# A change to a kernel

A Trainium2 kernel in raw Bass. Each change is traced through the code before it is run; then its result is given, and at the end why.

## The inputs

From the reference program:

~~~python
kernel_name = 'mk_macaron_d1_jaxref_r8_54efab'
_drawn_inputs = setup_inputs
def setup_inputs(seed: int=0):
    np.random.seed(seed)
    _w = jnp.asarray
    def _L0_attn_setup():
        import jax, jax.numpy as jnp
        import numpy as np
        B, S, D, H = (2, 256, 128, 16)
        HD = D // H
        def _rope_cos_sin(seq_len, head_dim, base=10000.0):
            i = jnp.arange(head_dim // 2, dtype=jnp.float32)
            theta = base ** (-2.0 * i / head_dim)
            m = jnp.arange(seq_len, dtype=jnp.float32)
            ang = jnp.outer(m, theta)
            return (jnp.cos(ang), jnp.sin(ang))
        def _apply_rope(x, cos, sin):
            xr = x[..., 0::2]
            xi = x[..., 1::2]
            c = cos[None, :, None, :]
            s = sin[None, :, None, :]
            out_r = xr * c - xi * s
            out_i = xr * s + xi * c
            return jnp.stack([out_r, out_i], axis=-1).reshape(x.shape)
        key = jax.random.key(seed)
        ks = jax.random.split(key, 7)
        sc = 1.0 / np.sqrt(D)
        return {'x': jax.random.normal(ks[0], (B, S, D), dtype=jnp.float32), 'wq_w': jax.random.normal(ks[1], (D, D), dtype=jnp.float32) * sc, 'wq_b': jax.random.normal(ks[2], (D,), dtype=jnp.float32) * 0.01, 'wk_w': jax.random.normal(ks[3], (D, D), dtype=jnp.float32) * sc, 'wk_b': jax.random.normal(ks[4], (D,), dtype=jnp.float32) * 0.01, 'wv_w': jax.random.normal(ks[5], (D, D), dtype=jnp.float32) * sc, 'wv_b': jax.random.normal(ks[6], (D,), dtype=jnp.float32) * 0.01}
    _L0_attn_in = _L0_attn_setup()
    def _L0_ffn_setup():
        import jax, jax.numpy as jnp
        import numpy as np
        key = jax.random.key(seed)
        k1, k2, k3, k4 = jax.random.split(key, 4)
        B, T, M = (4, 256, 128)
        E, F = (16, 512)
        x = jax.random.normal(k1, (B, T, M), dtype=jnp.float32) * 0.02
        Wg = jax.random.normal(k2, (M, E), dtype=jnp.float32) * 0.02
        w1 = jax.random.normal(k3, (E, M, F), dtype=jnp.float32) * 0.02
        w2 = jax.random.normal(k4, (E, F, M), dtype=jnp.float32) * 0.02
        return {'x': x, 'Wg': Wg, 'w1': w1, 'w2': w2}
    _L0_ffn_in = _L0_ffn_setup()
    _d = {'L0_attn_x': _L0_attn_in['x'], 'L0_attn_wq_w': _L0_attn_in['wq_w'], 'L0_attn_wq_b': _L0_attn_in['wq_b'], 'L0_attn_wk_w': _L0_attn_in['wk_w'], 'L0_attn_wk_b': _L0_attn_in['wk_b'], 'L0_attn_wv_w': _L0_attn_in['wv_w'], 'L0_attn_wv_b': _L0_attn_in['wv_b'], 'L0_ffn_Wg': _L0_ffn_in['Wg'], 'L0_ffn_w1': _L0_ffn_in['w1'], 'L0_ffn_w2': _L0_ffn_in['w2']}
    _x0 = _d['L0_attn_x']
    _d['L0_attn_x'] = jax.random.normal(jax.random.fold_in(jax.random.key(seed), 1), (8, 512, 128), dtype=_x0.dtype)
    del _x0
    return _d
def setup_inputs(seed=0):
    import zlib
    import numpy as np
    out = dict(_drawn_inputs(seed))
    spreads = {}
    factors = {'L0_attn_wq_b': 8.0,
     'L0_attn_wk_b': 8.0,
     'L0_attn_wv_b': 5.327,
     'L0_ffn_Wg': 8.0,
     'L0_ffn_w1': 8.0,
     'L0_ffn_w2': 8.0}
    for name, (base, spread) in spreads.items():
        noise = np.random.default_rng([zlib.crc32(name.encode()), seed]).standard_normal(out[name].shape)
        drawn = base * np.exp(spread * noise) if base else spread * noise
        out[name] = jnp.asarray(drawn.astype(out[name].dtype))
    for name, factor in factors.items():
        out[name] = (out[name] * factor).astype(out[name].dtype)
    return out
~~~

## The kernel

This version passes the check below. Parts that the changes do not touch are left out, as marked.

~~~python
from contextlib import ExitStack
import concourse.bass as bass
from concourse import mybir
ALU = mybir.AluOpType
ACT = mybir.ActivationFunctionType
AX = mybir.AxisListType
F32 = mybir.dt.float32
BF16 = mybir.dt.bfloat16
I32 = mybir.dt.int32
U32 = mybir.dt.uint32
P = 128
BATCH, SEQ, D = 8, 512, 128
TOKENS = BATCH * SEQ
TT = SEQ // P
EXPERTS, HID = 16, 512
# ... lines 16 to 19 left out
EPS = 1e-5
NOWHERE = 1 << 20
UNROLL = 4
class Steps:
    def __init__(self, eng, sem, start=0):
        self.eng, self.sem, self.start, self.n = eng, sem, start, 0
    def did(self, instruction):
        instruction.then_inc(self.sem, 1)
        self.n += 1
    def settle(self):
        self.eng.wait_ge(self.sem, self.start + self.n)
ROUTE_STEPS = 15
STAGES = 2
TILES = TOKENS // P
GROUP = 8
GROUPS = TILES // GROUP
TABLE = 2
# ... lines 37 to 47 stand in the diff
ALL_QUADS = BATCH * QUADS
PREPARED = 6
def macaron_block_kernel(nc, x, wq_t, wk_t, wv_t, qk_bias, v_bias, wg, w1, w2, rope, identity, count_mats,
                         expert_iota, token_number, out):
    SCALE = 1.0 / float(HEAD_DIM) ** 0.5
    with ExitStack() as ctx:
        def sb(name, shape, dt):
            return ctx.enter_context(nc.sbuf_tensor(name, shape, dt))
        def sem(name):
            return ctx.enter_context(nc.semaphore(name))
        y_rows = nc.dram_tensor("y_rows", (TOKENS + 1, D), F32).ap()
        slots = nc.dram_tensor("slots", (TOKENS, ROW), F32).ap()
        ident = sb("ident", [P, P], F32)
# ... lines 61 to 74 left out
        minus_half = sb("minus_half", [P, TT], F32)
# ... lines 76 to 80 left out
        first = sb("first", [P, TT], F32)
# ... lines 82 to 105 left out
        weight_of = sb("weight_of", [P, TILES], F32)
# ... lines 107 to 110 left out
        y_row_of = sb("y_row_of", [P, TILES], I32)
# ... lines 112 to 126 left out
        psum = ctx.enter_context(nc.psum_tensor("psum", [P, 8, 512], F32))
        consts_loaded = sem("consts_loaded")
        weights_loaded = sem("weights_loaded")
        w2_loaded = [sem(f"w2_loaded{c}") for c in range(EXPERTS // UNROLL)]
        x_loaded = [sem(f"x_loaded{g}") for g in range(GROUPS)]
        empty_ready = sem("empty_ready")
        slots_cleared = sem("slots_cleared")
        no_row_written = sem("no_row_written")
# ... lines 135 to 154 left out
        weights_ready = sem("weights_ready")
# ... lines 156 to 164 left out
        y_row_ready = sem("y_row_ready")
        slots_gathered = [sem(f"slots_gathered{k}") for k in range(UNROLL)]
        y_written = [sem(f"y_written{k}") for k in range(UNROLL)]
# ... lines 168 to 197 left out
        bias_sb = sb("bias_sb", [P, 4], F32)
        v_bias_sb = sb("v_bias_sb", [P, D], F32)
        rope_sb = sb("rope_sb", [P, 2, SEQ], F32)
        x1_rows = sb("x1_rows", [P, 4, TT, D], F32)
        prep_y = sb("prep_y", [P, 2, TT, D], F32)
        prep_stats = sb("prep_stats", [P, TT, 6], F32)
        prep_moments = sb("prep_moments", [P, TT, 2], F32)
        prep_spread = sb("prep_spread", [P, TT], F32)
        prep_rstd = sb("prep_rstd", [P, TT], F32)
        prep_xn = sb("prep_xn", [P, TT, D], F32)
        prep_xn_t = sb("prep_xn_t", [P, SEQ], F32)
        proj = sb("proj", [P, 4, SEQ], F32)
        turned = sb("turned", [P, 2, SEQ], F32)
        parts = sb("parts", [P, 2, 3, SEQ], BF16)
        v_flat = sb("v_flat", [P, 3, TT, D], F32)
        v_ring = sb("v_ring", [P, QUADS, TT, 4, 32], F32)
        q_ring = sb("q_ring", [P, QUADS, 2, SEQ], BF16)
        k_ring = sb("k_ring", [P, QUADS, 2, SEQ], BF16)
        ident_bf = sb("ident_bf", [P, P], BF16)
        neg_max = sb("neg_max", [P, 2, 2, UNITS], F32)
        shift_rest = sb("shift_rest", [P, 2, UNITS], F32)
        shift_parts = sb("shift_parts", [P, 2, 2, SHIFTS, UNITS], BF16)
        shift_t = sb("shift_t", [2 * SHIFTS * UNITS, P], BF16)
        probs = sb("probs", [P, TT, 4, SEQ], F32)
        out_t = sb("out_t", [P, SEQ], F32)
# ... lines 223 to 225 left out
        x_t = [probs[:, 2, 2 * s:2 * s + 2, :].rearrange("p a c -> p (a c)") for s in range(2)]
        marks = [probs[:, 3, 2 * s:2 * s + 2, :].rearrange("p a c -> p (a c)").bitcast(BF16)
                 .rearrange("p (t c) -> p t c", c=CAP) for s in range(2)]
# ... lines 229 to 234 stand in the diff
        prep_moments_ready = sem("prep_moments_ready")
        prep_rstd_ready = sem("prep_rstd_ready")
        prep_xn_ready = sem("prep_xn_ready")
        v_filled = sem("v_filled")
        ring_cleared = sem("ring_cleared")
        rope_step = sem("rope_step")
        roped = sem("roped")
        first_part_ready = sem("first_part_ready")
        rest_ready = sem("rest_ready")
        second_part_ready = sem("second_part_ready")
        parts_ready = sem("parts_ready")
        parts_written = [sem(f"parts_written{c}") for c in range(2)]
        quad_loaded = [sem(f"quad_loaded{g}") for g in range(QUADS)]
        shift_loaded = sem("shift_loaded")
# ... lines 249 to 253 left out
        shift_kept = sem("shift_kept")
        scores_placed = sem("scores_placed")
        scores_used = sem("scores_used")
        prep_placed = sem("prep_placed")
        prep_kept = sem("prep_kept")
# ... lines 259 to 288 left out
        def invert_group(pool, g):
            pool.wait_ge(all_moments_ready, g + 1)
            nc.gpsimd.tensor_tensor(all_rstd[:, group_tiles(g)], all_spread[:, group_tiles(g)], all_minus_half[:, :],
                                    ALU.pow).then_inc(all_rstd_ready, 1)
# ... lines 293 to 314 left out
        def choose_group(dve, steps, g):
# ... lines 316 to 321 left out
            nc.vector.tensor_tensor(below_of, logits, group_top[:, :].unsqueeze(2).broadcast_to([P, GROUP, EXPERTS]),
                                    ALU.subtract).then_inc(all_below_ready, 1)
# ... lines 324 to 336 left out
        def count_group(pe, g):
            bank, first = 4 + g % 2, GROUP * EXPERTS
# ... lines 339 to 351 left out
        def place_group(dve, steps, g):
# ... lines 353 to 359 left out
            nc.vector.tensor_tensor(carry[:, :], total, carry[:, :], ALU.add).then_inc(carried, 1)
# ... lines 361 to 386 left out
        def weigh_group(dve, g):
            dve.wait_ge(all_exp_ready, g + 1)
            nc.vector.tensor_reduce(group_sum[:, :], group_exp[:, :, :], AX.X, ALU.add).then_inc(sums_read, 1)
# ... lines 390 to 392 left out
            nc.vector.tensor_scalar(weight_of[:, group_tiles(g)], group_sum[:, :], 0.5, None, ALU.mult
                                    ).then_inc(weights_ready, 1)
# ... lines 395 to 404 left out
        def find_y_rows(pool, g):
# ... lines 406 to 410 left out
            nc.gpsimd.tensor_scalar(group_over[:, :], all_loc[:, tiles], float(CAP), float(2 * NO_ROW),
                                    ALU.is_ge, ALU.mult).then_inc(row_step, 1)
            pool.wait_ge(row_step, 4 * g + 2)
            nc.gpsimd.tensor_tensor(group_base[:, :], group_base[:, :], all_loc[:, tiles], ALU.add).then_inc(row_step, 1)
            pool.wait_ge(row_step, 4 * g + 3)
            nc.gpsimd.tensor_tensor(group_base[:, :], group_base[:, :], group_over[:, :], ALU.add).then_inc(row_step, 1)
# ... lines 417 to 641 left out
        def keep_slots_turned(act, n, k):
            act.wait_ge(slot_xn_t_placed, n + 1)
            nc.scalar.copy(slot_xn_t[:, k % 2, :], psum[:, k % 2, 0:CAP]).then_inc(slot_xn_t_ready, 1)
# ... lines 645 to 650 left out
        def scatter_rows(pool, n):
            k = n % UNROLL
            pool.wait_ge(y_used, n + 1)
            for s in range(ST):
                pool.indirect_dma_start(
# ... lines 656 to 658 left out
                    oob_is_err=False).then_inc(rows_written[k], 16)
        def write_y(sp, n):
            k = n % UNROLL
            sp.wait_ge(y_used, n + 1)
            sp.dma_start(y_rows[n * CAP:(n + 1) * CAP, :].rearrange("(s p) c -> p s c", p=P), new_rows[:, k, :, 0:D]
                         ).then_inc(y_written[k], 16)
# ... lines 665 to 689 left out
        def pe_experts(pe, layer):
            first, last = layer * EXPERTS, (layer + 1) * EXPERTS
# ... lines 692 to 698 left out
        def act_experts(act, layer):
            first, last = layer * EXPERTS, (layer + 1) * EXPERTS
# ... lines 701 to 703 left out
            for n in range(first, last):
# ... lines 705 to 710 left out
                if n == 6:
                    act.wait_ge(empty_ready, 4)
                    act.dma_start(y_rows[TOKENS:TOKENS + 1, :], empty[0:1, 0:D]).then_inc(no_row_written, 16)
                    clear_slots(act)
        def dve_experts(dve, layer):
            first, last = layer * EXPERTS, (layer + 1) * EXPERTS
# ... lines 717 to 741 left out
        RING_ORDER = ring_order()
        RING_AT = {item: at for at, item in enumerate(RING_ORDER)}
        def ring_bank(item):
            return 2 + 2 * (RING_AT[item] % 3)
        def wait_ring(pe, item):
            if RING_AT[item] >= 3:
                kind, q, j = RING_ORDER[RING_AT[item] - 3]
                pe.wait_ge(scores_used if kind == "scores" else max_used, q * UNITS + j + 1)
# ... lines 750 to 777 left out
        def bench_done(what):
            kind, n = what[:2]
            if kind == "weighed":
                return o_kept, n + 1
            if kind == "shift":
                return shift_kept, n + 1
            if kind == "sums":
                return attended_ready, n + 1
            if kind == "tokens":
                return xn_t_ready, n + 1
            if kind == "logits":
                return below_ready, n + 1
            if kind == "counts":
                return route_step, route_start(n) + 9
            return prep_kept, n * PREPARED + {"turn": 1, "project": 2 + what[-1], "v": PREPARED}[kind]
        BENCH_ORDER = bench_order()
        BENCH = dict(BENCH_ORDER)
        BENCH |= {("turn", 0): 2, ("v", 0): 7} | {("project", 0, c): 3 + c for c in range(4)}
        def wait_bench(pe, what):
            at = BENCH_ORDER.index((what, BENCH[what])) if (what, BENCH[what]) in BENCH_ORDER else 0
            for earlier, bank in reversed(BENCH_ORDER[:at]):
                if bank == BENCH[what]:
                    pe.wait_ge(*bench_done(earlier))
                    return
        def load_x1(sp, n):
            if n >= 4:
# ... lines 804 to 825 stand in the diff
        def add_first_y(dve, n):
            wait_y(dve, n)
            for t in range(TT):
                i = nc.vector.scalar_tensor_tensor(x1_rows[:, n % 4, t, :], prep_y[:, n % 2, t, :],
# ... lines 830 to 835 stand in the diff
                                    weight_of[:, n * TT:(n + 1) * TT].unsqueeze(2).broadcast_to([P, TT, D]), ALU.mult
                                    ).then_inc(y_weighed, 1)
            pool.wait_ge(y_weighed, n - 1)
            nc.gpsimd.tensor_tensor(x1_rows[:, n % 4, :, :], x1_rows[:, n % 4, :, :], prep_y[:, n % 2, :, :], ALU.add
# ... lines 840 to 865 stand in the diff
            i.then_inc(prep_xn_ready, 1)
        def prep_turn(pe, n):
            pe.wait_ge(prep_xn_ready, n + 1)
            wait_bench(pe, ("turn", n))
            for t in range(TT):
                i = nc.tensor.transpose(psum[:, BENCH["turn", n], t * P:(t + 1) * P], prep_xn[:, t, :], ident[:, :])
            i.then_inc(prep_placed, 1)
        def prep_keep_turned(act, n):
            act.wait_ge(prep_placed, n * PREPARED + 1)
            nc.scalar.copy(prep_xn_t[:, :], psum[:, BENCH["turn", n], :]).then_inc(prep_kept, 1)
        def project(pe, n, c):
            pe.wait_ge(prep_kept, n * PREPARED + 1)
            wait_bench(pe, ("project", n, c))
            w = (wq_sb, wk_sb)[c // 2][:, c % 2, :]
            nc.tensor.matmul(psum[:, BENCH["project", n, c], :], w, prep_xn_t[:, :], start=True, stop=True
                             ).then_inc(prep_placed, 1)
        def keep_projection(act, n, c):
            act.wait_ge(prep_placed, n * PREPARED + 2 + c)
            if n > 0:
                act.wait_ge(roped, (n - 1) * 2 + 1 + c // 2)
            nc.scalar.activation(proj[:, c, :], psum[:, BENCH["project", n, c], :], ACT.Identity,
                                 bias=bias_sb[:, c:c + 1]).then_inc(prep_kept, 1)
        def project_v(pe, n):
            pe.wait_ge(prep_kept, n * PREPARED + 1)
            wait_bench(pe, ("v", n))
            for t in range(TT):
                i = nc.tensor.matmul(psum[:, BENCH["v", n], t * D:(t + 1) * D], prep_xn_t[:, t * P:(t + 1) * P],
                                     wv_sb[:, :], start=True, stop=True)
            i.then_inc(prep_placed, 1)
        def keep_v(act, n):
            act.wait_ge(prep_placed, (n + 1) * PREPARED)
            if n >= 3:
                act.wait_ge(v_filled, (n - 2) * QUADS)
            nc.scalar.copy(v_flat[:, n % 3, :, :], psum[:, BENCH["v", n], :].rearrange("p (t d) -> p t d", t=TT)
                           ).then_inc(prep_kept, 1)
        def rotate(eng, unit, n, c):
            eng.wait_ge(prep_kept, n * PREPARED + 3 + 2 * c)
# ... lines 903 to 952 stand in the diff
            if q >= QUADS:
                pool.wait_ge(o_placed, q - QUADS + 1)
            nc.gpsimd.tensor_tensor(
                v_ring[:, g, :, :, 0:HEAD_DIM],
                v_flat[:, n % 3, :, 32 * g:32 * g + 32].rearrange("p t (h d) -> p t h d", h=4),
                v_bias_sb[:, 32 * g:32 * g + 32].rearrange("p (h d) -> p h d", h=4).unsqueeze(1)
                .broadcast_to([P, TT, 4, HEAD_DIM]), ALU.add).then_inc(v_filled, 1)
        def max_pair(pe, q, j):
            n, g = divmod(q, QUADS)
            pair, tile = divmod(j, TT)
            if j == 0:
                pe.wait_ge(quad_loaded[g], (n + 1) * 64)
            wait_ring(pe, ("max", q, j))
            for par in range(2):
                rows = slice(64 * par, 64 * par + ROWS)
                i = nc.tensor.matmul(psum[:, ring_bank(("max", q, j)) + par, :],
# ... lines 969 to 971 left out
        def take_max(dve, q, j):
# ... lines 973 to 975 left out
            dve.wait_ge(max_placed, q * UNITS + j + 1)
            nc.vector.tensor_reduce(neg_max[:, q % 2, :, j], psum[:, bank:bank + 2, :], AX.X, ALU.max,
                                    negate=True).then_inc(max_used, 1)
        def split_shift(pool, q):
            largest, parts_of = neg_max[:, q % 2, :, :], shift_parts[:, q % 2, :, :, :]
            pool.wait_ge(max_used, (q + 1) * UNITS)
# ... lines 982 to 990 left out
            nc.gpsimd.tensor_tensor(parts_of[:, :, 2, :], shift_rest[:, :, :], parts_of[:, :, 1, :], ALU.subtract
                                    ).then_inc(shift_ready, 1)
        def turn_shift(pe, q):
            pe.wait_ge(shift_ready, q + 1)
            wait_bench(pe, ("shift", q))
            nc.tensor.matmul(psum[0:2 * SHIFTS * UNITS, BENCH["shift", q], 0:P],
                             shift_parts[:, q % 2, :, :, :].rearrange("p a i j -> p (a i j)"), ident_bf[:, :],
                             start=True, stop=True).then_inc(shift_placed, 1)
        def keep_shift(act, q):
            act.wait_ge(shift_placed, q + 1)
# ... lines 1001 to 1012 stand in the diff
            if j == 0:
                pe.wait_ge(shift_loaded, (q + 1) * 32)
            wait_ring(pe, ("scores", q, j))
            for par in range(2):
                rows = slice(64 * par, 64 * par + ROWS + SHIFTS)
                i = nc.tensor.matmul(psum[:, ring_bank(("scores", q, j)) + par, :],
                                     k_ring[rows, g, pair, tile * P:(tile + 1) * P], q_ring[rows, g, pair, :],
                                     start=True, stop=True)
            i.then_inc(scores_placed, 1)
        def exponential(act, q, j):
            tile, pair = divmod(j, 2)
            bank = ring_bank(("scores", q, j))
            act.wait_ge(scores_placed, q * UNITS + j + 1)
            nc.scalar.activation(probs[:, tile, 2 * pair:2 * pair + 2, :], psum[:, bank:bank + 2, :], ACT.Exp, scale=SCALE
                                 ).then_inc(scores_used, 1)
        def weigh(pe, q, tile, half):
# ... lines 1029 to 1031 left out
            if half == 0:
                pe.wait_ge(scores_used, q * UNITS + 2 * tile + 2)
            columns = slice(half * (SEQ // 2), (half + 1) * (SEQ // 2))
# ... lines 1035 to 1040 left out
        def keep_sums(act, q):
            act.wait_ge(o_placed, q + 1)
            nc.scalar.copy(out_t[:, :], psum[:, BENCH["weighed", q], :]).then_inc(o_kept, 1)
# ... lines 1044 to 1050 left out
        def divide(dve, q):
# ... lines 1052 to 1056 left out
            if g == 0 and q > 0:
                dve.wait_ge(x2_ready, q // QUADS)
            nc.vector.tensor_tensor(
                attended[:, :, 32 * g:32 * g + 32].rearrange("p t (h d) -> p t h d", h=4), sums[:, :, :, 0:HEAD_DIM],
                weight[:, :, :].unsqueeze(3).broadcast_to([P, TT, 4, HEAD_DIM]), ALU.mult).then_inc(attended_ready, 1)
        def add_residual(eng, unit, b):
            s = b % 2
            eng.wait_ge(attended_ready, (b + 1) * QUADS)
            if b >= 2:
                eng.wait_ge(dispatched[s], 16 * TT * (b // 2))
            if b > 0:
                eng.wait_ge(x2_passed, b * 16)
# ... lines 1069 to 1074 left out
        def pe_batch(pe, b):
            uses = batch_bench(b)
            for g in range(QUADS):
                q = b * QUADS + g
                for j in range(UNITS):
# ... lines 1080 to 1082 left out
                    if (g, j) in uses:
                        kind, n = uses[g, j][:2]
# ... lines 1085 to 1202 left out
        attention_constants = [(wq_sb[:, :, :], wq_t), (wk_sb[:, :, :], wk_t), (wv_sb[:, :], wv_t),
                               (bias_sb[:, :], qk_bias), (v_bias_sb[:, :], v_bias.broadcast_to([P, D])),
                               (rope_sb[:, :, :], rope)]
        def load_x(sp, g):
            for half in range(2):
                first = (2 * g + half) * SEQ
                tiles = slice(g * GROUP + half * TT, g * GROUP + (half + 1) * TT)
# ... lines 1210 to 1220 left out
        def _(sp):
            for g in range(GROUPS):
# ... lines 1223 to 1225 left out
            for n in range(EXPERTS):
                load_w1(sp, n + UNROLL)
                write_y(sp, n)
                if n == 2:
                    for dst, src in attention_constants:
                        sp.dma_start(dst, src).then_inc(weights_loaded, 16)
# ... lines 1232 to 1244 stand in the diff
                sp.wait_ge(dispatched[s], 16 * TT * (BATCH // STAGES))
            for n in range(EXPERTS, EXPERTS + UNROLL):
                load_slots(sp, n)
# ... lines 1248 to 1253 left out
        def _(pool):
            nc.gpsimd.memset(all_minus_half[:, :], -0.5).then_inc(empty_ready, 1)
            nc.gpsimd.memset(minus_half[:, :], -0.5).then_inc(empty_ready, 1)
# ... lines 1257 to 1268 left out
            for g in range(GROUPS):
                fill_table_rhs(pool, g)
            pool.wait_ge(table_ready, 1)
# ... lines 1272 to 1289 stand in the diff
            scatter_tokens(pool, LAST_ROUTED, LAST_ROUTED % 2)
            pool.wait_ge(x2_passed, 16 * BATCH)
            pool_experts(pool)
        @block.vector
        def _(dve):
# ... lines 1295 to 1299 left out
            steps = Steps(dve, group_step)
            measure_group(dve, 0)
            centre_gate(dve)
            for g in range(0, GROUPS, 2):
# ... lines 1304 to 1308 left out
            nc.vector.memset(carry[:, :], 0.0).then_inc(route_step, 1)
            nc.vector.tensor_copy(ident_bf[:, :], ident[:, :])
            nc.vector.memset(k_ring[:, :, :, :], 1.0).then_inc(ring_cleared, 1)
# ... lines 1312 to 1324 stand in the diff
            attend_all(dve, dve_batch)
            divide(dve, LAST_QUAD)
            add_residual(dve, nc.vector, BATCH - 1)
            dve.wait_ge(x2_ready, BATCH)
            s = (BATCH - 1) % 2
            steps = Steps(dve, route_step, route_start(LAST_ROUTED))
            measure(dve, steps, s)
            choose(dve, steps, LAST_ROUTED, BENCH["logits", BATCH - 1])
            route(dve, steps, LAST_ROUTED, s, BENCH["counts", BATCH - 1], BATCH - 1)
            dve_experts(dve, 1)
        @block.scalar
        def _(act):
            for dst, src in routing_constants:
                act.dma_start(dst, src).then_inc(consts_loaded, 16)
            for g in range(GROUPS):
                keep_group(act, g)
# ... lines 1341 to 1352 stand in the diff
            gate_exponentials(act, LAST_ROUTED)
            act_experts(act, 1)
        @block.tensor
        def _(pe):
# ... lines 1357 to 1371 left out
            add_to_table(pe, 1)
            count_group(pe, 3)
            add_to_table(pe, 2)
# ... lines 1375 to 1390 stand in the diff
            for half in range(2):
                weigh(pe, LAST_QUAD, TT - 1, half)
# ... lines 1393 to 1395 left out
            turn_tokens(pe, LAST_ROUTED, s, BENCH["tokens", BATCH - 1])
            gate_logits(pe, LAST_ROUTED, s, BENCH["logits", BATCH - 1])
            wait_bench(pe, ("counts", BATCH - 1))
            count_places(pe, LAST_ROUTED, BENCH["counts", BATCH - 1])
            pe_experts(pe, 1)
def kernel(L0_attn_x, L0_attn_wq_w, L0_attn_wq_b, L0_attn_wk_w, L0_attn_wk_b, L0_attn_wv_w, L0_attn_wv_b,
# ... lines 1402 to 1406 left out
    quad, par, feat, pair = np.meshgrid(np.arange(QUADS), np.arange(2), np.arange(HEAD_DIM), np.arange(2),
# ... lines 1408 to 1443 left out
~~~

## The check

Each version is built for the chip and then run in the instruction-level simulator with its race detector on. The run must end, and the outputs must be finite and agree with the reference within bounds. A version can fail by a data race, a semaphore race, a deadlock, NaN or inf, wrong values, a read of memory that it has not written, or a refusal by the build. The simulator fills memory that was never written with NaN and refuses most reads of bytes that still belong to an earlier tile.

## Change 1, to the kernel above

~~~diff
--- before.py
+++ after.py
@@ -37,11 +37,13 @@
 NO_ROW = TOKENS
 HEADS, HEAD_DIM = 16, 8
 QUADS = HEADS // 4
-Q_PARTS = (0, 0, 0, 1, 1, 2)
-K_PARTS = (0, 1, 2, 0, 1, 0)
+Q_PARTS = (0, 0, 0, 1, 2, 1)
+K_PARTS = (1, 2, 0, 0, 0, 1)
 SLOTS = len(Q_PARTS)
-PART_SLOTS = (((0, 2, 1, 0), (3, 4, 1, 1), (5, 5, 1, 2)),
-              ((0, 3, 3, 0), (5, 5, 1, 0), (1, 4, 3, 1), (2, 2, 1, 2)))
+PARTS = 3
+HALF_BANKS = (0, 2)
+PART_SLOTS = (((0, 2, 1), (3, 5, 2), (4, 4, 1)),
+              ((2, 4, 1), (0, 5, 5), (1, 1, 1)))
 ROWS = SLOTS * HEAD_DIM
 SHIFTS = 3
 UNITS = 8
@@ -229,6 +231,12 @@
         qk_rows = nc.dram_tensor("qk_rows", (BATCH, 2, SLOTS, P, SEQ), BF16).ap()
         x1_loaded = [sem(f"x1_loaded{s}") for s in range(4)]
         y_gathered = [sem(f"y_gathered{s}") for s in range(2)]
+        half_gathered = [sem(f"half_gathered{h}") for h in range(2)]
+        half_step = sem("half_step")
+        half_moments_ready = sem("half_moments_ready")
+        half_rstd_ready = sem("half_rstd_ready")
+        half_xn_ready = sem("half_xn_ready")
+        half_placed = sem("half_placed")
         x1_ready = sem("x1_ready")
         y_weighed = sem("y_weighed")
         prep_stats_ready = sem("prep_stats_ready")
@@ -804,22 +812,26 @@
                 sp.wait_ge(x2_ready, n - 3)
             sp.dma_start(x1_rows[:, n % 4, :, :], x[n * SEQ:(n + 1) * SEQ, :].rearrange("(t p) d -> p t d", p=P)
                          ).then_inc(x1_loaded[n % 4], 16)
+        def gather_y_tile(pool, n, t, gathered):
+            pool.indirect_dma_start(
+                out=prep_y[:, n % 2, t, :], out_offset=None, in_=y_rows[:, :],
+                in_offset=bass.IndirectOffsetOnAxis(ap=y_row_of[:, n * TT + t:n * TT + t + 1].bitcast(U32), axis=0),
+                bounds_check=TOKENS, oob_is_err=False).then_inc(gathered, 16)
         def gather_y(pool, n):
-            if n == 0:
-                pool.wait_ge(no_row_written, 16)
-                pool.wait_ge(y_row_ready, GROUPS)
-                for k in range(UNROLL):
-                    pool.wait_ge(y_written[k], 16 * (EXPERTS // UNROLL))
             if n >= 2:
                 pool.wait_ge(x1_ready, n - 1)
             for t in range(TT):
-                pool.indirect_dma_start(
-                    out=prep_y[:, n % 2, t, :], out_offset=None, in_=y_rows[:, :],
-                    in_offset=bass.IndirectOffsetOnAxis(ap=y_row_of[:, n * TT + t:n * TT + t + 1].bitcast(U32), axis=0),
-                    bounds_check=TOKENS, oob_is_err=False).then_inc(y_gathered[n % 2], 16)
+                gather_y_tile(pool, n, t, y_gathered[n % 2])
+        def gather_first_y(pool):
+            pool.wait_ge(no_row_written, 16)
+            pool.wait_ge(y_row_ready, GROUPS)
+            for k in range(UNROLL):
+                pool.wait_ge(y_written[k], 16 * (EXPERTS // UNROLL))
+            for t in range(TT):
+                gather_y_tile(pool, 0, t, half_gathered[t // 2])
         def wait_y(eng, n):
             eng.wait_ge(x1_loaded[n % 4], 16 * (n // 4 + 1))
-            eng.wait_ge(y_gathered[n % 2], 16 * TT * (n // 2 + 1))
+            eng.wait_ge(y_gathered[n % 2], 16 * TT * (n // 2 + n % 2))
             eng.wait_ge(weights_ready, GROUPS)
             if n > 0:
                 eng.wait_ge(x1_ready, n)
@@ -830,6 +842,58 @@
                                                    weight_of[:, n * TT + t:n * TT + t + 1], x1_rows[:, n % 4, t, :],
                                                    ALU.mult, ALU.add)
             i.then_inc(x1_ready, 1)
+        def add_half(dve, h):
+            if h == 0:
+                dve.wait_ge(x1_loaded[0], 16)
+                dve.wait_ge(weights_ready, GROUPS)
+            dve.wait_ge(half_gathered[h], 16 * 2)
+            for t in (2 * h, 2 * h + 1):
+                i = nc.vector.scalar_tensor_tensor(x1_rows[:, 0, t, :], prep_y[:, 0, t, :], weight_of[:, t:t + 1],
+                                                   x1_rows[:, 0, t, :], ALU.mult, ALU.add)
+            return i
+        def measure_half(dve, steps, h):
+            tiles = (2 * h, 2 * h + 1)
+            for t in tiles:
+                i = nc.vector.bn_stats(prep_stats[:, t, :], x1_rows[:, 0, t, :])
+            steps.did(i)
+            steps.settle()
+            for t in tiles:
+                i = nc.vector.bn_aggr(prep_moments[:, t, :], prep_stats[:, t, :])
+            steps.did(i)
+            steps.settle()
+            nc.vector.tensor_scalar(prep_spread[:, 2 * h:2 * h + 2], prep_moments[:, 2 * h:2 * h + 2, 1], EPS, None,
+                                    ALU.add).then_inc(half_moments_ready, 1)
+        def invert_half(pool, h):
+            pool.wait_ge(half_moments_ready, h + 1)
+            nc.gpsimd.tensor_tensor(prep_rstd[:, 2 * h:2 * h + 2], prep_spread[:, 2 * h:2 * h + 2],
+                                    minus_half[:, 0:2], ALU.pow).then_inc(half_rstd_ready, 1)
+        def normalize_half(dve, h):
+            dve.wait_ge(half_rstd_ready, h + 1)
+            for t in (2 * h, 2 * h + 1):
+                i = nc.vector.tensor_scalar(prep_xn[:, t, :], x1_rows[:, 0, t, :], prep_moments[:, t, 0:1],
+                                            prep_rstd[:, t:t + 1], ALU.subtract, ALU.mult)
+            return i
+        def turn_half(pe, h):
+            pe.wait_ge(half_xn_ready, h + 1)
+            for t in (2 * h, 2 * h + 1):
+                i = nc.tensor.transpose(psum[:, HALF_BANKS[h], t * P:(t + 1) * P], prep_xn[:, t, :], ident[:, :])
+            return i
+        def keep_half_turned(act, h):
+            columns = slice(2 * h * P, 2 * (h + 1) * P)
+            if h == 0:
+                act.wait_ge(half_placed, 1)
+            else:
+                act.wait_ge(prep_placed, 1)
+            return nc.scalar.copy(prep_xn_t[:, columns], psum[:, HALF_BANKS[h], columns])
+        def rotate_placed(dve, c, side):
+            at = 2 * c + side
+            dve.wait_ge(prep_placed, 2 + at)
+            nc.vector.scalar_tensor_tensor(proj[:, at, :], psum[:, BENCH["project", 0, at], :], bias_sb[:, at:at + 1],
+                                           rope_sb[:, side, :], ALU.add, ALU.mult).then_inc(prep_kept, 1)
+        def add_rotated(dve, c):
+            dve.wait_ge(prep_kept, 3 + 2 * c)
+            nc.vector.tensor_tensor(turned[:, c, :], proj[:, 2 * c, :], proj[:, 2 * c + 1, :], ALU.add
+                                    ).then_inc(roped, 1)
         def add_y(pool, n):
             wait_y(pool, n)
             nc.gpsimd.tensor_tensor(prep_y[:, n % 2, :, :], prep_y[:, n % 2, :, :],
@@ -840,26 +904,24 @@
                                     ).then_inc(x1_ready, 1)
         def prep_measure(dve, n):
             dve.wait_ge(x1_ready, n + 1)
-            if n > 0:
-                dve.wait_ge(prep_xn_ready, n)
+            dve.wait_ge(prep_xn_ready, n)
             for t in range(TT):
                 i = nc.vector.bn_stats(prep_stats[:, t, :], x1_rows[:, n % 4, t, :])
             i.then_inc(prep_stats_ready, 1)
-            dve.wait_ge(prep_stats_ready, n * 2 + 1)
+            dve.wait_ge(prep_stats_ready, n * 2 - 1)
             for t in range(TT):
                 i = nc.vector.bn_aggr(prep_moments[:, t, :], prep_stats[:, t, :])
             i.then_inc(prep_stats_ready, 1)
-            dve.wait_ge(prep_stats_ready, n * 2 + 2)
+            dve.wait_ge(prep_stats_ready, n * 2)
             nc.vector.tensor_scalar(prep_spread[:, :], prep_moments[:, :, 1], EPS, None, ALU.add
                                     ).then_inc(prep_moments_ready, 1)
         def prep_invert(pool, n):
-            pool.wait_ge(prep_moments_ready, n + 1)
+            pool.wait_ge(prep_moments_ready, n)
             nc.gpsimd.tensor_tensor(prep_rstd[:, :], prep_spread[:, :], minus_half[:, :], ALU.pow
                                     ).then_inc(prep_rstd_ready, 1)
         def prep_normalize(eng, unit, n):
-            eng.wait_ge(prep_rstd_ready, n + 1)
-            if n > 0:
-                eng.wait_ge(prep_placed, (n - 1) * PREPARED + 1)
+            eng.wait_ge(prep_rstd_ready, n)
+            eng.wait_ge(prep_placed, (n - 1) * PREPARED + 1)
             for t in range(TT):
                 i = unit.tensor_scalar(prep_xn[:, t, :], x1_rows[:, n % 4, t, :], prep_moments[:, t, 0:1],
                                        prep_rstd[:, t:t + 1], ALU.subtract, ALU.mult)
@@ -903,50 +965,54 @@
             unit.tensor_tensor(proj[:, 2 * c, :], proj[:, 2 * c, :], rope_sb[:, 0, :], ALU.mult)
             unit.tensor_tensor(proj[:, 2 * c + 1, :], proj[:, 2 * c + 1, :], rope_sb[:, 1, :], ALU.mult
                                     ).then_inc(rope_step, 1)
-            eng.wait_ge(rope_step, n * 2 + (c + 1))
+            eng.wait_ge(rope_step, (n - 1) * 2 + (c + 1))
             unit.tensor_tensor(turned[:, c, :], proj[:, 2 * c, :], proj[:, 2 * c + 1, :], ALU.add
                                     ).then_inc(roped, 1)
-        def keep_first_part(eng, unit, n, c):
+        def keep_first_part(eng, copy, n, c):
             eng.wait_ge(roped, n * 2 + (c + 1))
             if n > 0:
-                eng.wait_ge(parts_written[c], n * (16 * len(PART_SLOTS[c])))
-            unit.tensor_copy(parts[:, c, 0, :], turned[:, c, :]).then_inc(first_part_ready, 1)
+                eng.wait_ge(parts_written[c], n * 16 * PARTS)
+            copy(parts[:, c, 0, :], turned[:, c, :]).then_inc(first_part_ready, 1)
         def take_rest(eng, unit, n, c):
             eng.wait_ge(first_part_ready, n * 2 + (c + 1))
             unit.tensor_tensor(turned[:, c, :], turned[:, c, :], parts[:, c, 0, :], ALU.subtract
                                     ).then_inc(rest_ready, 1)
-        def keep_second_part(eng, unit, n, c):
+        def keep_second_part(eng, copy, n, c):
             eng.wait_ge(rest_ready, n * 2 + (c + 1))
-            unit.tensor_copy(parts[:, c, 1, :], turned[:, c, :]).then_inc(second_part_ready, 1)
+            copy(parts[:, c, 1, :], turned[:, c, :]).then_inc(second_part_ready, 1)
         def keep_third_part(eng, unit, n, c):
             eng.wait_ge(second_part_ready, n * 2 + (c + 1))
             unit.tensor_tensor(parts[:, c, 2, :], turned[:, c, :], parts[:, c, 1, :], ALU.subtract
                                     ).then_inc(parts_ready, 1)
         def split(eng, unit, n, c):
-            keep_first_part(eng, unit, n, c)
+            keep_first_part(eng, unit.tensor_copy, n, c)
             take_rest(eng, unit, n, c)
-            keep_second_part(eng, unit, n, c)
+            keep_second_part(eng, unit.tensor_copy, n, c)
             keep_third_part(eng, unit, n, c)
-        def write_parts(sp, n, c):
-            sp.wait_ge(parts_ready, n * 2 + (c + 1))
-            for first, last, step, part in PART_SLOTS[c]:
-                count = (last - first) // step + 1
-                sp.dma_start(qk_rows[n, c, first:last + 1:step, :, :].rearrange("s f t -> f s t"),
-                             parts[:, c, part, :].unsqueeze(1).broadcast_to([P, count, SEQ])
-                             ).then_inc(parts_written[c], 16)
+        def write_part(eng, n, c, part):
+            eng.wait_ge((first_part_ready, second_part_ready, parts_ready)[part], n * 2 + (c + 1))
+            first, last, step = PART_SLOTS[c][part]
+            count = (last - first) // step + 1
+            eng.dma_start(qk_rows[n, c, first:last + 1:step, :, :].rearrange("s f t -> f s t"),
+                          parts[:, c, part, :].unsqueeze(1).broadcast_to([P, count, SEQ])
+                          ).then_inc(parts_written[c], 16)
+        def write_parts(eng, n, c):
+            for part in range(PARTS):
+                write_part(eng, n, c, part)
+        def load_side(eng, q, c):
+            n, g = divmod(q, QUADS)
+            eng.wait_ge(parts_written[c], (n + 1) * 16 * PARTS)
+            if q >= QUADS:
+                eng.wait_ge(scores_placed, (q - QUADS + 1) * UNITS)
+            for par in range(2):
+                ring = (q_ring, k_ring)[c][64 * par:64 * par + ROWS, g, :, :]
+                features = slice(16 * (2 * g + par), 16 * (2 * g + par + 1))
+                eng.dma_start(ring.rearrange("p h s -> p (h s)"),
+                              qk_rows[n, c, :, features, :].rearrange("s (d h) t -> s d (h t)", h=2)
+                              ).then_inc(quad_loaded[g], 16)
         def load_quad(sp, q):
-            n, g = divmod(q, QUADS)
             for c in range(2):
-                sp.wait_ge(parts_written[c], (n + 1) * (16 * len(PART_SLOTS[c])))
-            if q >= QUADS:
-                sp.wait_ge(scores_placed, (q - QUADS + 1) * UNITS)
-            for c in range(2):
-                for par in range(2):
-                    ring = (q_ring, k_ring)[c][64 * par:64 * par + ROWS, g, :, :]
-                    features = slice(16 * (2 * g + par), 16 * (2 * g + par + 1))
-                    sp.dma_start(ring.rearrange("p h s -> p (h s)"),
-                                 qk_rows[n, c, :, features, :].rearrange("s (d h) t -> s d (h t)", h=2)
-                                 ).then_inc(quad_loaded[g], 16)
+                load_side(sp, q, c)
         def fill_v(pool, q):
             n, g = divmod(q, QUADS)
             pool.wait_ge(prep_kept, (n + 1) * PREPARED)
@@ -1001,12 +1067,14 @@
             if q > 0:
                 act.wait_ge(shift_loaded, q * 32)
             nc.scalar.copy(shift_t[:, :], psum[0:2 * SHIFTS * UNITS, BENCH["shift", q], 0:P]).then_inc(shift_kept, 1)
+        def load_shift_side(eng, q, par):
+            eng.wait_ge(shift_kept, q + 1)
+            first = 64 * par + ROWS
+            eng.dma_start(q_ring[first:first + SHIFTS, q % QUADS, :, :],
+                          shift_t[par * SHIFTS * UNITS:(par + 1) * SHIFTS * UNITS, :]).then_inc(shift_loaded, 16)
         def load_shift(sp, q):
-            sp.wait_ge(shift_kept, q + 1)
             for par in range(2):
-                first = 64 * par + ROWS
-                sp.dma_start(q_ring[first:first + SHIFTS, q % QUADS, :, :],
-                             shift_t[par * SHIFTS * UNITS:(par + 1) * SHIFTS * UNITS, :]).then_inc(shift_loaded, 16)
+                load_shift_side(sp, q, par)
         def score_pair(pe, q, j):
             g = q % QUADS
             tile, pair = divmod(j, 2)
@@ -1232,13 +1300,13 @@
                 if n in (4, 6, 8):
                     load_x1(sp, n // 2 - 2)
             sp.wait_ge(ring_cleared, 2)
-            for c in range(2):
-                write_parts(sp, 0, c)
-            for q in range(3):
+            write_parts(sp, 0, 0)
+            load_side(sp, 0, 0)
+            for q in (1, 2):
                 load_quad(sp, q)
-            for c in range(2):
-                write_parts(sp, 1, c)
-            load_shift(sp, 0)
+            load_shift_side(sp, 0, 0)
+            write_parts(sp, 1, 0)
+            write_parts(sp, 1, 1)
             attend_all(sp, sp_batch)
             pass_x2(sp, BATCH - 1)
             for s in range(STAGES):
@@ -1272,18 +1340,23 @@
             pool_first_experts(pool)
             pool.wait_ge(slots_cleared, 16)
             pool.wait_ge(weights_loaded, 16 * len(attention_constants))
-            for n in range(2):
-                gather_y(pool, n)
-                prep_invert(pool, n)
+            gather_first_y(pool)
+            for h in range(2):
+                invert_half(pool, h)
+            gather_y(pool, 1)
+            prep_invert(pool, 1)
             gather_y(pool, 2)
-            pool.wait_ge(parts_ready, 2)
-            for c in range(2):
-                rotate(pool, nc.gpsimd, 1, c)
-                split(pool, nc.gpsimd, 1, c)
-            add_y(pool, 2)
             for q in range(QUADS):
                 fill_v(pool, q)
+            rotate(pool, nc.gpsimd, 1, 0)
+            keep_first_part(pool, nc.gpsimd.tensor_copy, 1, 0)
+            take_rest(pool, nc.gpsimd, 1, 0)
             split_shift(pool, 0)
+            keep_second_part(pool, nc.gpsimd.tensor_copy, 1, 0)
+            keep_third_part(pool, nc.gpsimd, 1, 0)
+            rotate(pool, nc.gpsimd, 1, 1)
+            split(pool, nc.gpsimd, 1, 1)
+            add_y(pool, 2)
             attend_all(pool, pool_batch)
             invert_deviation(pool, LAST_ROUTED, LAST_ROUTED % 2)
             scale_logits(pool, LAST_ROUTED, LAST_ROUTED % 2)
@@ -1312,13 +1385,27 @@
             nc.vector.memset(v_ring[:, :, :, :, HEAD_DIM:HEAD_DIM + 1], 1.0)
             nc.vector.memset(v_ring[:, :, :, :, HEAD_DIM + 1:], 0.0).then_inc(ring_cleared, 1)
             dve_experts(dve, 0)
-            for n in range(2):
-                add_first_y(dve, n)
-                prep_measure(dve, n)
-                prep_normalize(dve, nc.vector, n)
-            for c in range(2):
-                rotate(dve, nc.vector, 0, c)
-                split(dve, nc.vector, 0, c)
+            steps = Steps(dve, half_step)
+            for h in range(2):
+                i = add_half(dve, h)
+                steps.did(i)
+                steps.settle()
+                measure_half(dve, steps, h)
+            normalize_half(dve, 0).then_inc(half_xn_ready, 1)
+            normalize_half(dve, 1).then_inc(half_xn_ready, 1)
+            dve.wait_ge(weights_loaded, 16 * len(attention_constants))
+            rotate_placed(dve, 0, 0)
+            rotate_placed(dve, 0, 1)
+            add_rotated(dve, 0)
+            rotate_placed(dve, 1, 0)
+            take_rest(dve, nc.vector, 0, 0)
+            rotate_placed(dve, 1, 1)
+            keep_third_part(dve, nc.vector, 0, 0)
+            add_rotated(dve, 1)
+            split(dve, nc.vector, 0, 1)
+            add_first_y(dve, 1)
+            prep_measure(dve, 1)
+            prep_normalize(dve, nc.vector, 1)
             for q in range(2):
                 for j in range(UNITS):
                     take_max(dve, q, j)
@@ -1341,12 +1428,20 @@
                 load_w2(act, g)
             act_experts(act, 0)
             act.wait_ge(weights_loaded, 16 * len(attention_constants))
-            for n in range(2):
-                prep_keep_turned(act, n)
-                for c in range(4):
-                    keep_projection(act, n, c)
-                keep_v(act, n)
+            keep_half_turned(act, 0)
+            keep_half_turned(act, 1).then_inc(prep_kept, 1)
+            keep_first_part(act, nc.scalar.copy, 0, 0)
+            keep_second_part(act, nc.scalar.copy, 0, 0)
+            keep_v(act, 0)
+            act.wait_ge(ring_cleared, 2)
+            write_parts(act, 0, 1)
+            load_side(act, 0, 1)
+            prep_keep_turned(act, 1)
+            for c in range(4):
+                keep_projection(act, 1, c)
+            keep_v(act, 1)
             keep_shift(act, 0)
+            load_shift_side(act, 0, 1)
             attend_all(act, act_batch)
             keep_sums(act, LAST_QUAD)
             keep_turned(act, LAST_ROUTED, (BATCH - 1) % 2, BENCH["tokens", BATCH - 1])
@@ -1375,16 +1470,21 @@
             add_to_table(pe, 3)
             pe_experts(pe, 0)
             pe.wait_ge(weights_loaded, 16 * len(attention_constants))
-            for n in range(2):
-                prep_turn(pe, n)
-                for c in range(4):
-                    project(pe, n, c)
-                project_v(pe, n)
+            turn_half(pe, 0).then_inc(half_placed, 1)
+            turn_half(pe, 1).then_inc(prep_placed, 1)
+            for c in range(4):
+                project(pe, 0, c)
+            project_v(pe, 0)
             pe.wait_ge(ring_cleared, 2)
             pe.wait_ge(prep_kept, PREPARED)
+            prep_turn(pe, 1)
             for q in range(2):
                 for j in range(UNITS):
                     max_pair(pe, q, j)
+                    if (q, j) in ((0, 2), (0, 3), (0, 4), (0, 5)):
+                        project(pe, 1, j - 2)
+                    if (q, j) == (0, 6):
+                        project_v(pe, 1)
                     if (q, j) == (1, 1):
                         turn_shift(pe, 0)
             attend_all(pe, pe_batch)
~~~

### Trace

**1. The diff, hunk by hunk.**
- Constants: slot tables `Q_PARTS`, `K_PARTS`, `PART_SLOTS`; new `PARTS = 3`, `HALF_BANKS = (0, 2)`.
- New semaphores: `half_gathered`, `half_step`, `half_moments_ready`, `half_rstd_ready`, `half_xn_ready`, `half_placed`.
- `gather_y` is split; batch 0 gathers into `half_gathered`; `wait_y` has a new count on `y_gathered`.
- Half helpers for batch 0: `x1_rows`, `prep_stats`, `prep_moments`, `prep_spread`, `prep_rstd`, `prep_xn`, banks 0 and 2, `prep_xn_t`. `rotate_placed` and `add_rotated` go from PSUM to `proj` and `turned`.
- `prep_measure`, `prep_invert`, `prep_normalize`: counts shifted.
- `rotate`: `rope_step` count shifted; the split helpers take a copy function; `write_part`, `load_side`, `load_shift_side`.
- SP, Pool, DVE, ACT and PE preludes: new order for batches 0 and 1.

**2. Slot tables.** Q part 0 sits at slots 0, 1, 2, given by `(0, 2, 1)`; part 1 at 3 and 5, given by `(3, 5, 2)`; part 2 at 4. K part 0 sits at 2, 3, 4; part 1 at 0 and 5, given by `(0, 5, 5)`, slice `0:6:5`; part 2 at 1. The pairs are (0,1), (0,2), (0,0), (1,0), (2,0), (1,1), the same six products as before. Three DMAs per side give 48, matching `(n + 1) * 16 * PARTS`. Closed.

**3. Gathers.** Batch 0 puts two DMAs on each `half_gathered[h]`, and `add_half` waits 32. For `y_gathered[n % 2]`: n=1 waits 64·(0+1)=64, the first four on index 1. n=2 waits 64·(1+0)=64, the first four on index 0, since batch 0 no longer uses it. n=3 waits 128. These counts agree.

**4. Half chain on DVE and Pool.** `add_half(0)` increments `half_step` through `steps.did(i)` and settles at 1. `measure_half` settles at 2 and 3, then gives `half_moments_ready` 1. The second half reaches `half_step` 6 and `half_moments_ready` 2. `invert_half` waits 1 and 2 and reads `minus_half[:, 0:2]`, a 2-column operand matching its output. `normalize_half` waits `half_rstd_ready` 1 and 2, which also covers the moments, because Pool waited on the later spread instruction. No cycle is present here.

**5. PE and ACT for batch 0.** `turn_half` waits `half_xn_ready` 1 and 2, both given by the two `normalize_half(...).then_inc(half_xn_ready, 1)` lines. Bank 0 holds columns 0..255 and bank 2 holds 256..511; ACT copies those same columns. The half 0 copy precedes the half 1 copy, and only the second increments `prep_kept` to 1. The Trainium skill's PSUM page warns of engines meeting in one bank and quadrant; here the halves use different banks, so PE filling bank 2 cannot meet ACT reading bank 0. Projections then fill banks 3 to 6, and V fills bank 7.

**6. Is `prep_kept` counted in one order?** Its increments for batch 0 are ACT turned (1), DVE `rotate_placed` four times, and ACT `keep_v`. `add_rotated(dve, 0)` waits 3. `keep_v` cannot have run, because ACT first waits `roped` ≥ 1 in `keep_first_part`. `add_rotated(dve, 1)` waits 5. ACT reaches `keep_v` after `rest_ready` 1, given by `take_rest(dve, nc.vector, 0, 0)`. DVE issues `rotate_placed(dve, 1, 1)` only after that `take_rest`. PE has no printed wait that holds V back for it. So the fifth increment may come from `keep_v` or from `rotate_placed(1, 1)`. By durations, ACT has one more copy to finish before `keep_v`, so the DVE increment normally comes first. This is a possible semaphore race, left open as schedule-dependent.

**7. Split of batch 0.** `first_part_ready` 1 comes from ACT, then DVE waits for it before `take_rest`. `second_part_ready` 1 comes from ACT and is waited for by DVE's third part. Then `split(dve, nc.vector, 0, 1)` brings `first_part_ready`, `rest_ready`, `second_part_ready` and `parts_ready` to 2. SP can write side 0 and ACT side 1. Removing Pool's `wait_ge(parts_ready, 2)` raises the question whether Pool's batch 1 increments may overtake. Pool's `rotate` waits `prep_kept` ≥ 6+3=9, and ACT makes 7 to 9 only after `write_parts(act, 0, 1)` waited `parts_ready` ≥ 2. That closes.

**8. DVE enters batch 1: `add_first_y(dve, 1)`.** It calls `wait_y(dve, 1)`. `x1_loaded[1]` needs 16, loaded by SP during the experts. `y_gathered[1]` needs 64; Pool's `gather_y(pool, 1)` has no `x1_ready` wait, since n is below 2. Then comes `if n > 0: eng.wait_ge(x1_ready, n)`, which is `x1_ready` ≥ 1.

Who gives the first `x1_ready`? Formerly it was `add_first_y(dve, 0)`, ending `i.then_inc(x1_ready, 1)`. The new DVE prelude has no such call. `add_half` returns `i`, and the prelude does `steps.did(i)`, where `Steps.did` increments only its own semaphore, `half_step`. `measure_half` increments `half_step` and `half_moments_ready`; `normalize_half` increments `half_xn_ready`. None touches `x1_ready`.

The remaining printed increments are `add_first_y(dve, 1)` itself, behind this wait, and `add_y(pool, n)`. `add_y(pool, 2)` begins with `wait_y(pool, 2)`, needing `x1_ready` ≥ 2. So the count stays 0 and DVE stops.

**9. Can another engine free it?** Pool performs `gather_y(pool, 1)`, then `prep_invert(pool, 1)` waits `prep_moments_ready` ≥ 1, given only by DVE's `prep_measure(1)` behind the stop. PE, after `prep_kept` 6, executes `prep_turn(pe, 1)`, waiting `prep_xn_ready` ≥ 2. ACT, after its side 1 loads, waits in `prep_keep_turned(act, 1)` for `prep_placed` ≥ 7, which PE never gives. SP waits in `load_shift_side` for a shift that needs PE, or in `write_parts(sp, 1, 0)`. All stop.

**10. A second break of the same kind.** `prep_measure(dve, 1)` now waits `prep_xn_ready` ≥ 1 unconditionally, and that semaphore is incremented only at the end of `prep_normalize`, whose first call is the later `prep_normalize(dve, nc.vector, 1)`. Batch 0 signals `half_xn_ready` instead. The moments, rstd and stats counts were shifted down by one batch, while `prep_turn` keeps `n + 1` = 2 for `prep_xn_ready`. Even with `x1_ready` supplied, DVE would stop here.

**11. Remaining orders.** The PE order turn 1, project 1, V 1, shift 0 matches the earlier bench sequence; `bench_order` itself is left out. `load_side` on two queues totals four DMAs, 64 per batch and quad, as `max_pair` expects.

**12. Weighing.** The missing `x1_ready` and `prep_xn_ready` increments for batch 0 stop the kernel on every schedule. The `prep_kept` overlap in step 6 lies earlier in the program but depends on the schedule; it is the main alternative if the detector reports unordered increments first. The forecast is a hang, with DVE at `x1_ready` ≥ 1 and the other engines behind it.

Verdict before the run: it deadlocks (chance of passing: 3 in 100).

### Result

The version failed with a semaphore race.

~~~text
SemaphoreRace: DVE (I-2528) waits for semaphore $232 prep_kept >= 5, which can be met by DVE (I-2524) (incremented it to 5) and also by Activation (I-4071) (incremented it to 6): on hardware the wait may pass after either.
~~~

## Trying a fix

Step 6: the wait for 5 is `add_rotated(dve, 1)`, the DVE increment is `rotate_placed(dve, 1, 1)`, Activation's 6 is `keep_v(act, 0)`. `keep_v` must follow the fifth increment. Steps 8 and 10 hold too: batch 0 must supply `x1_ready` and `prep_xn_ready`.

~~~diff
--- before.py
+++ after.py
@@ -875,5 +875,8 @@
             return i
         def turn_half(pe, h):
-            pe.wait_ge(half_xn_ready, h + 1)
+            if h == 0:
+                pe.wait_ge(half_xn_ready, 1)
+            else:
+                pe.wait_ge(prep_xn_ready, 1)
             for t in (2 * h, 2 * h + 1):
                 i = nc.tensor.transpose(psum[:, HALF_BANKS[h], t * P:(t + 1) * P], prep_xn[:, t, :], ident[:, :])
@@ -1389,9 +1392,13 @@
             for h in range(2):
                 i = add_half(dve, h)
-                steps.did(i)
-                steps.settle()
+                if h == 0:
+                    steps.did(i)
+                    steps.settle()
+                else:
+                    i.then_inc(x1_ready, 1)
+                    dve.wait_ge(x1_ready, 1)
                 measure_half(dve, steps, h)
             normalize_half(dve, 0).then_inc(half_xn_ready, 1)
-            normalize_half(dve, 1).then_inc(half_xn_ready, 1)
+            normalize_half(dve, 1).then_inc(prep_xn_ready, 1)
             dve.wait_ge(weights_loaded, 16 * len(attention_constants))
             rotate_placed(dve, 0, 0)
@@ -1433,4 +1440,5 @@
             keep_first_part(act, nc.scalar.copy, 0, 0)
             keep_second_part(act, nc.scalar.copy, 0, 0)
+            act.wait_ge(prep_kept, PREPARED - 1)
             keep_v(act, 0)
             act.wait_ge(ring_cleared, 2)
~~~

ACT increments `prep_kept` to 6 only after all five earlier increments, and DVE reaches the fifth without needing `keep_v`. `x1_ready` and `prep_xn_ready` each gain one increment for batch 0, so `wait_y(dve, 1)`, `prep_measure(dve, 1)` and `prep_turn(pe, 1)` can be met. The next `prep_xn_ready` increment waits for PE's second half. The remaining risk is in the left-out bench order and batch lists, which the new order of batch 1 must fit. Chance of passing: 77 in 100.

The patched version passed the check.

The run confirms the three mends together: the race is gone and the kernel ends with agreeing outputs; it was not run on a chip. The hunks for `x1_ready` and `prep_xn_ready` were not tested alone, so the hang they remove rests on the printed lines. The patch cures the race, and gives up the chance for ACT's `keep_v(act, 0)` to run before DVE's last rotation. Batch 0's halves and their order stay.

## Why change 1 failed

The message rests on this rule: where every increment adds 1, as on `prep_kept`, an increment that a wait does not count must be ordered after that wait, or after the increments that it counts. ACT's `keep_v(act, 0)` was ordered after neither, because `rest_ready` 1, the last thing it needs from DVE, comes before `rotate_placed(dve, 1, 1)`.

In the earlier kernel every `prep_kept` increment came from ACT, in order.

The hidden fault has another rule: a wait at a running count needs every batch that the count includes to give its share. Batch 0 gave none to `x1_ready` or `prep_xn_ready`.

On a chip the wait can pass early, as the message says. Whether `proj[:, 3, :]` is then read stale is unclear: `keep_third_part` stands between the two, and the Trainium skill's VectorE page reports that one intervening DVE op removed the measured stale reads.

The trace in hindsight. Step 6 found the exact pair, then closed wrongly: "left open as schedule-dependent". It assumed that likely durations matter. The message faults a wait that "can be met by" one increment "and also by" another, so a missing order suffices whichever increment comes first.

Step 12 repeated the error by ranking the hang first. DVE's program issues `add_rotated(dve, 1)` before `add_first_y(dve, 1)`, so the racy wait is met before DVE can stop on `x1_ready`. That order was printed.

The hang of steps 8 to 10 follows from the printed lines, but no run showed it: the race ended the first check, and the patched version supplies both increments.

Step 9 also offers `write_parts(sp, 1, 0)` as SP's stop. It comes after `load_shift_side(sp, 0, 0)`, where SP would already be held.

To carry over. When a change moves some increments of a counting semaphore to a second engine, check for each wait on it that every increment which the wait does not count is ordered after the wait or after the increments that it counts; likely timing does not close that, and the earliest such wait in program order outranks a later hang.
